# Layer-1 attention scores: two-deep score buffer in PSUM and a new issue order for the score matmuls on TensorE

A Trainium2 kernel in raw Bass, reviewed for correctness before it was run.

## The reference

~~~python
import numpy as np
import jax
import jax.numpy as jnp
def _softmax(x, axis=-1):
    return jax.nn.softmax(x, axis=axis)
def _gelu(x):
    return jax.nn.gelu(x, approximate=True)
def _silu(x):
    return jax.nn.silu(x)
def _sigmoid(x):
    return jax.nn.sigmoid(x)
def _layernorm(x, axis=-1, eps=1e-5):
    m = jnp.mean(x, axis=axis, keepdims=True)
    v = jnp.var(x, axis=axis, keepdims=True)
    return (x - m) / jnp.sqrt(v + eps)
def _scatter_add(tgt, idx, src, axis=0):
    return tgt.at[idx].add(src)
def _segment_sum(src, seg, n):
    return jax.ops.segment_sum(src, seg, n)
kernel_name = 'mk_adj_preln_d2_adj_512_d3a94c'
def setup_inputs(seed: int = 0):
    np.random.seed(seed)
    _w = jnp.asarray
    def _rec_inputs():
        import jax
        import jax.numpy as jnp
        _gk = jax.random.key(seed)
        x = -0.0002928 + 1 * jax.random.normal(jax.random.fold_in(_gk, 1), (128, 128, 512), jnp.float32)
        _a = jax.random.bernoulli(jax.random.fold_in(_gk, 2), 0.125, (128, 128, 128))
        _a = jnp.logical_or(_a, jnp.swapaxes(_a, -1, -2))
        adj = _a
        return x, adj
    x, adj = _rec_inputs()
    def _L0_gnn_setup():
        import jax, jax.numpy as jnp
        import numpy as np
        HEAD_NUM = 8
        THRESHOLD = 0.1
        NEG = -10000000000.0
        COS_EPS = 1e-08
        B, S, D = (8, 1024, 512)
        D_OUT = 512
        key = jax.random.key(seed)
        ks = jax.random.split(key, 12)
        embs = jax.random.normal(ks[0], (B, S, D), dtype=jnp.float32)
        lengths = jax.random.randint(ks[1], (B,), S // 2, S + 1)
        pad = jnp.arange(S)[None, :] >= lengths[:, None]
        score_mask = pad[:, :, None] | pad[:, None, :]
        sc = 1.0 / np.sqrt(D)
        mk = lambda k, shp: jax.random.normal(k, shp, dtype=jnp.float32) * sc
        return {'embs': embs, 'score_mask': score_mask, 'map_w': mk(ks[2], (D, D)), 'map_b': jnp.zeros((D,), jnp.float32), 'q_w': mk(ks[3], (D, D)), 'q_b': jnp.zeros((D,), jnp.float32), 'k_w': mk(ks[4], (D, D)), 'k_b': jnp.zeros((D,), jnp.float32), 'gcn_map_w': mk(ks[5], (D_OUT, D)), 'gcn_map_b': jnp.zeros((D_OUT,), jnp.float32), 'gcn_W': jax.random.normal(ks[6], (D_OUT // HEAD_NUM, D_OUT // HEAD_NUM), dtype=jnp.float32) * (1.0 / np.sqrt(D_OUT // HEAD_NUM))}
    _L0_gnn_all = _L0_gnn_setup()
    _L0_gnn_in = {k: v for k, v in _L0_gnn_all.items() if k in ('map_w', 'map_b', 'q_w', 'q_b', 'k_w', 'k_b', 'gcn_map_w', 'gcn_map_b', 'gcn_W', )}
    del _L0_gnn_all
    def _L1_gnn_setup():
        import jax, jax.numpy as jnp
        import numpy as np
        QUERY_DIM = 512
        HEADS = 4
        DIM_HEAD = 64
        INNER = HEADS * DIM_HEAD
        B, N = (4, 2048)
        key = jax.random.key(seed)
        ks = jax.random.split(key, 6)
        s = 1.0 / np.sqrt(QUERY_DIM)
        x = jax.random.normal(ks[0], (B, N, QUERY_DIM), dtype=jnp.float32)
        adjacency_mask = jax.random.randint(ks[1], (B, N, N), 0, 2) > 0
        Wq = jax.random.normal(ks[2], (QUERY_DIM, INNER), dtype=jnp.float32) * s
        Wk = jax.random.normal(ks[3], (QUERY_DIM, INNER), dtype=jnp.float32) * s
        Wv = jax.random.normal(ks[4], (QUERY_DIM, INNER), dtype=jnp.float32) * s
        Wo = jax.random.normal(ks[5], (INNER, QUERY_DIM), dtype=jnp.float32) * (1.0 / np.sqrt(INNER))
        bo = jnp.zeros((QUERY_DIM,), dtype=jnp.float32)
        return {'x': x, 'adjacency_mask': adjacency_mask, 'Wq': Wq, 'Wk': Wk, 'Wv': Wv, 'Wo': Wo, 'bo': bo}
    _L1_gnn_all = _L1_gnn_setup()
    _L1_gnn_in = {k: v for k, v in _L1_gnn_all.items() if k in ('Wq', 'Wk', 'Wv', 'Wo', 'bo', )}
    del _L1_gnn_all
    return {
        "x": x,
        "adj": adj,
        "L0_gnn_map_w": _L0_gnn_in["map_w"],
        "L0_gnn_map_b": _L0_gnn_in["map_b"],
        "L0_gnn_q_w": _L0_gnn_in["q_w"],
        "L0_gnn_q_b": _L0_gnn_in["q_b"],
        "L0_gnn_k_w": _L0_gnn_in["k_w"],
        "L0_gnn_k_b": _L0_gnn_in["k_b"],
        "L0_gnn_gcn_map_w": _L0_gnn_in["gcn_map_w"],
        "L0_gnn_gcn_map_b": _L0_gnn_in["gcn_map_b"],
        "L0_gnn_gcn_W": _L0_gnn_in["gcn_W"],
        "L1_gnn_Wq": _L1_gnn_in["Wq"],
        "L1_gnn_Wk": _L1_gnn_in["Wk"],
        "L1_gnn_Wv": _L1_gnn_in["Wv"],
        "L1_gnn_Wo": _L1_gnn_in["Wo"],
        "L1_gnn_bo": _L1_gnn_in["bo"],
    }
def reference(x, adj, L0_gnn_map_w, L0_gnn_map_b, L0_gnn_q_w, L0_gnn_q_b, L0_gnn_k_w, L0_gnn_k_b, L0_gnn_gcn_map_w, L0_gnn_gcn_map_b, L0_gnn_gcn_W, L1_gnn_Wq, L1_gnn_Wk, L1_gnn_Wv, L1_gnn_Wo, L1_gnn_bo):
    import jax
    import jax.numpy as jnp
    def _L0_gnn_ref(embs, score_mask, map_w, map_b, q_w, q_b, k_w, k_b, gcn_map_w, gcn_map_b, gcn_W):
        import jax, jax.numpy as jnp
        import numpy as np
        HEAD_NUM = 8
        THRESHOLD = 0.1
        NEG = -10000000000.0
        COS_EPS = 1e-08
        B, S, D = (8, 1024, 512)
        D_OUT = 512
        b, s, d = embs.shape
        h, dk = (HEAD_NUM, d // HEAD_NUM)
        sm = score_mask[:, None, :, :]
        keep = (~sm[..., 0:1]).astype(embs.dtype)
        m = embs @ map_w.T + map_b
        sem = m.reshape(b, s, h, dk).transpose(0, 2, 1, 3)
        norm = jnp.maximum(jnp.linalg.norm(sem, axis=-1, keepdims=True), COS_EPS)
        n = sem / norm
        cos = jnp.einsum('bhsd,bhtd->bhst', n, n)
        cos = cos * (~sm).astype(cos.dtype)
        cos_adj = (cos > THRESHOLD).astype(embs.dtype)
        q = (m @ q_w.T + q_b).reshape(b, s, h, dk).transpose(0, 2, 1, 3)
        k = (m @ k_w.T + k_b).reshape(b, s, h, dk).transpose(0, 2, 1, 3)
        scores = jnp.einsum('bhsd,bhtd->bhst', q, k) / jnp.sqrt(jnp.asarray(dk, embs.dtype))
        scores = jnp.where(sm, NEG, scores)
        p_attn = jax.nn.softmax(scores, axis=-1) * keep
        adj = cos_adj * p_attn
        hk = gcn_map_w.shape[0] // h
        sem_h = (embs @ gcn_map_w.T + gcn_map_b).reshape(b, s, h, hk).transpose(2, 0, 1, 3)
        adj_h = adj.transpose(1, 0, 2, 3)
        Ax = jnp.einsum('hbst,hbtd->hbsd', adj_h, sem_h)
        AxW = Ax @ gcn_W.T
        denom = adj_h.sum(-1, keepdims=True) + 1.0
        out = jax.nn.relu(AxW / denom)
        out = out.transpose(1, 2, 0, 3).reshape(b, s, h * hk)
        return out
    def _L1_gnn_ref(x, adjacency_mask, Wq, Wk, Wv, Wo, bo):
        import jax, jax.numpy as jnp
        import numpy as np
        QUERY_DIM = 512
        HEADS = 4
        DIM_HEAD = 64
        INNER = HEADS * DIM_HEAD
        B, N = (4, 2048)
        scale = DIM_HEAD ** (-0.5)
        def split_heads(t):
            b, n, _ = t.shape
            return t.reshape(b, n, HEADS, DIM_HEAD).transpose(0, 2, 1, 3)
        q = split_heads(x @ Wq)
        k = split_heads(x @ Wk)
        v = split_heads(x @ Wv)
        sim = jnp.einsum('bhid,bhjd->bhij', q, k) * scale
        neg = -jnp.finfo(sim.dtype).max
        sim = jnp.where(adjacency_mask[:, None, :, :], sim, neg)
        attn = jax.nn.softmax(sim, axis=-1)
        out = jnp.einsum('bhij,bhjd->bhid', attn, v)
        out = out.transpose(0, 2, 1, 3).reshape(x.shape[0], x.shape[1], INNER)
        return out @ Wo + bo
    h = jnp.maximum(_layernorm(x, axis=-1), 0.0)
    x = x + _L0_gnn_ref(h, adj, L0_gnn_map_w, L0_gnn_map_b, L0_gnn_q_w, L0_gnn_q_b, L0_gnn_k_w, L0_gnn_k_b, L0_gnn_gcn_map_w, L0_gnn_gcn_map_b, L0_gnn_gcn_W)
    h = jnp.maximum(_layernorm(x, axis=-1), 0.0)
    x = x + _L1_gnn_ref(h, adj, L1_gnn_Wq, L1_gnn_Wk, L1_gnn_Wv, L1_gnn_Wo, L1_gnn_bo)
    return x
_drawn_inputs = setup_inputs
def setup_inputs(seed=0):
    import zlib
    import numpy as np
    out = dict(_drawn_inputs(seed))
    spreads = {'L0_gnn_map_b': (0.0, 0.8),
     'L0_gnn_q_b': (0.0, 0.8),
     'L0_gnn_k_b': (0.0, 0.8),
     'L0_gnn_gcn_map_b': (0.0, 0.295),
     'L1_gnn_bo': (0.0, 0.1)}
    factors = {'L0_gnn_map_w': 6.078, 'L0_gnn_q_w': 7.426, 'L0_gnn_k_w': 7.44}
    for name, (base, spread) in spreads.items():
        noise = np.random.default_rng([zlib.crc32(name.encode()), seed]).standard_normal(out[name].shape)
        drawn = base * np.exp(spread * noise) if base else spread * noise
        out[name] = jnp.asarray(drawn.astype(out[name].dtype))
    for name, factor in factors.items():
        out[name] = (out[name] * factor).astype(out[name].dtype)
    return out
~~~

## The kernel before

This version passed the check below.

Parts that the change does not touch are left out, as marked.

~~~python
from contextlib import ExitStack
import numpy as np
import concourse.bass as bass
from concourse import mybir
from concourse.alu_op_type import AluOpType as ALU
ACT = mybir.ActivationFunctionType
AX_X = mybir.AxisListType.X
F32 = mybir.dt.float32
F32R = mybir.dt.float32r
BF16 = mybir.dt.bfloat16
F16 = mybir.dt.float16
I32 = mybir.dt.int32
U8 = mybir.dt.uint8
P = 128
B, D = 128, 512
KT = D // P
QUAD = 4
GROUPS = B // QUAD
DH = 64
H0, H1 = 8, 4
PAIRS0, PAIRS1 = H0 // 2, H1 // 2
INNER = H1 * DH
KINDS1 = {"q": KT, "k": KT, "v": KT, "o": PAIRS1}
HB = 4
RING = 20
MADE = 2 * QUAD
HELD = MADE + QUAD
VW = DH + 2
F16_SCALE = 2.0 ** 14
H_NORM2 = float(D)
EXPONENT_BITS = 0x7F800000
THRESHOLD = 0.1
SCALE = DH ** -0.5
LN_EPS = 1e-5
NORM_EPS2 = 1e-16
NEG0 = -1e10 / SCALE
FLOAT_MAX = 3.4028234e38
NEG1 = -3.3895e38
RSQRT_SEED = 1597463007.0
NEWTON = 3
THRESHOLD_SCALED = float(np.float32(THRESHOLD)) * F16_SCALE ** 2
EXCLUDED = 3e38
LN_OPS = 5 + 4 * NEWTON
SCALE_STEPS = 6
NORM_OPS = 3 + 4 * NEWTON
BASE = 2
def count(n):
    return BASE + n
def chained(pool, sem, first, total):
    done = [0]
    def link(ins):
# ... lines 52 to 54 left out
        if done[0] < total:
            pool.wait_ge(sem, first + done[0])
    return link
def rsqrt_steps(nc, link, y, v, vh, a, minus_half, three_halves):
# ... lines 59 to 61 left out
    for _ in range(NEWTON):
# ... lines 63 to 65 left out
        link(tt(y, a, y, ALU.mult))
def row_stats(nc, dve, x, st, bn_done, first):
    nc.vector.bn_stats(st[:, 0:6], x).then_inc(bn_done, 1)
    dve.wait_ge(bn_done, first + 1)
    nc.vector.bn_aggr(st[:, 6:8], st[:, 0:6]).then_inc(bn_done, 1)
def layer_norm_factors(nc, pool, bn_done, ln_chain, first_graph, width, ln_st, consts):
# ... lines 72 to 83 left out
    if width == QUAD:
        pool.wait_ge(ln_chain, first + LN_OPS)
        pool.sem_inc(ln_chain, LN_OPS)
def slot(hh):
    return 2 * (hh % 2) + hh // 2
def mask_scores(nc, dve, s_ready, n, masked, scores, mask, negmax):
    dve.wait_ge(s_ready, n)
    for i in range(HB):
        last = nc.vector.tensor_tensor_reduce(masked[:, i], scores[:, i // 2, (i % 2) * P:(i % 2 + 1) * P], mask, -1.0,
                                              FLOAT_MAX, ALU.add, ALU.min, negmax[:, i:i + 1])
    return last
def power_of_two(nc, dve, chain, first, bound2, y, scale, inverse, exponent, least=1e-30):
    nc.vector.tensor_scalar(bound2, bound2, 4.0 * H_NORM2, least, ALU.mult, ALU.max).then_inc(chain, 1)
    dve.wait_ge(chain, first + 1)
    nc.vector.tensor_scalar(y.bitcast(I32), bound2.bitcast(I32), -0.5, RSQRT_SEED, ALU.mult, ALU.add).then_inc(chain, 1)
    dve.wait_ge(chain, first + 2)
    nc.vector.tensor_scalar(y, y, F16_SCALE, None, ALU.mult).then_inc(chain, 1)
    dve.wait_ge(chain, first + 3)
    nc.vector.tensor_tensor(scale.bitcast(I32), y.bitcast(I32), exponent, ALU.bitwise_and).then_inc(chain, 1)
    dve.wait_ge(chain, first + 4)
    nc.vector.reciprocal(inverse, scale).then_inc(chain, 1)
    dve.wait_ge(chain, first + 5)
def column_norms(nc, out, ones, squares, kts):
    for kt in range(kts):
# ... lines 108 to 121 left out
def layer0(nc, next_layer, next_weights, x, adj, map_w, map_wT, map_b, q_wT, q_b, k_wT, k_b, gmap_w, gmap_b, gcn_WT, x1):
    with ExitStack() as ctx:
        def sb(name, shape, dt=F32):
            return ctx.enter_context(nc.sbuf_tensor(name, shape, dt))
        def bank(name):
            return ctx.enter_context(nc.psum_tensor(name, [P, 512], F32))
        def sem(name):
            return ctx.enter_context(nc.semaphore(name))
# ... lines 130 to 179 left out
        o_sb, o_stored = next_layer["o_sb"], next_layer["o_stored"]
        bias_rows = [t[:].rearrange("p h n -> p (h n)") for t in (probs, cprobs)]
        squares = {k: t.rearrange("p s h n -> p (s h n)").bitcast(BF16).rearrange("p (k n) -> p k n", k=KT)
                   for k, t in (("m", cpT[:, 0:2]), ("v", cpT[:, 2:4]), ("q", c16[:].rearrange("p a s h n -> p a (s h) n")), ("k", cpT[:, 0:2]))}
        ps_sc = [ctx.enter_context(nc.psum_tensor(f"ps_sc{n}", [P, 2, 512], F32)) for n in range(2)]
        ps_s = [both[:, :, 0:2 * P] for both in ps_sc]
        ps_c = [both[:, :, 2 * P:] for both in ps_sc]
        ps_av = [bank("ps_av0"), bank("ps_av1")]
# ... lines 188 to 203 left out
        cpT_loaded = [sem(f"cpT_loaded{n}") for n in range(2)]
        pj_ready, s_ready, av_ready = pe_sems = [sem(n) for n in ("pj_ready", "s_ready", "av_ready")]
        relu_done, hhi_done, q_done, k_done, sq_done, nhi_done, exp_done, cph_done, vhi_done = act_sems = [
            sem(n) for n in ("relu_done", "hhi_done", "q_done", "k_done", "sq_done", "nhi_done", "exp_done", "cph_done",
                             "vhi_done")]
        bn_done, sum_done, n_done, epi_chain, hlo_done, m_done, v_done, nlo_done, negmax_done, cp_done, cpl_done = dve_sems = [
            sem(n) for n in ("bn_done", "sum_done", "n_done", "epi_chain", "hlo_done", "m_done", "v_done",
                             "nlo_done", "negmax_done", "cp_done", "cpl_done")]
        mask_ready, res_done, ln_chain, norm_chain, vlo_done = pool_sems = [
            sem(n) for n in ("mask_ready", "res_done", "ln_chain", "norm_chain", "vlo_done")]
# ... lines 214 to 218 left out
        EPI_OPS = 3
# ... lines 220 to 237 left out
        def _(sp):
# ... lines 239 to 263 left out
            def transpose_n(g, j):
                sp.wait_ge(nlo_done, count(QUAD * g + j + 1))
                if g >= 2:
                    sp.wait_ge(s_ready, count(8 * (g - 2) + 2 * j + 2))
                sp.dma_start_transpose(nT[:, g % 2, j], n16[:, j % 2]).then_inc(nT_loaded[j % 2], 16)
            def transpose_p(n):
# ... lines 270 to 329 left out
        def _(pool):
# ... lines 331 to 338 left out
            def convert_mask(t):
                par = t % 2
                pool.wait_ge(mask_loaded[par], 16 * (t // 2 + 1))
                if t >= 2:
                    pool.wait_ge(negmax_done, count(2 * QUAD * (t - 1)))
                    pool.wait_ge(epi_chain, count(EPI_OPS * 2 * QUAD * (t - 1)))
                if t == GROUPS:
                    nc.gpsimd.tensor_scalar(mask[:, par], mask_u8[:, par], -NEG1, NEG1, ALU.mult, ALU.add).then_inc(mask_ready, 1)
                    return
                nc.gpsimd.tensor_scalar(bound[:, par, :], mask_u8[:, par, :, 0], EXCLUDED, THRESHOLD_SCALED, ALU.mult, ALU.add)
                nc.gpsimd.tensor_scalar(mask[:, par], mask_u8[:, par], NEG0, None, ALU.mult).then_inc(mask_ready, 1)
            def head_norms(g, j):
                pool.wait_ge(sum_done, count(QUAD * g + j + 2))
# ... lines 352 to 405 left out
        def _(act):
# ... lines 407 to 417 left out
            def q_copy(g, b):
                act.wait_ge(pj_ready, projected("q", g, b))
                nc.scalar.activation(q_sb[:, g % 2, b], projection_bank("q", g, b)[:], ACT.Identity, bias=qb[:, b:b + 1],
                                     scale=unscale["q"]).then_inc(q_done, 1)
            def k_copy(g, b):
                act.wait_ge(pj_ready, projected("k", g, b))
                nc.scalar.activation(k_sb[:, g % 2, b], projection_bank("k", g, b)[:], ACT.Identity, bias=kb[:, b:b + 1],
                                     scale=unscale["k"]).then_inc(k_done, 1)
            def square(g, j):
# ... lines 427 to 437 left out
            def exps(n):
                u = n % 8
                act.wait_ge(negmax_done, count(n + 1))
                act.wait_ge(cp_done, count(n))
                act.wait_ge(epi_chain, count(EPI_OPS * (n - 3)) if n >= 3 else BASE)
                for hh in range(HB):
                    i = slot(hh)
                    last = nc.scalar.activation(probs[:, i], probs[:, i], ACT.Exp, bias=negmax[:, u % 2, i:i + 1], scale=-1.0,
                                                accum_out=zsum[:, u % 4, hh:hh + 1])
                last.then_inc(exp_done, 1)
# ... lines 448 to 473 left out
            def qk1_copy(c):
                act.wait_ge(qk1_ready, c + 1)
                if c % 2 == 0:
                    nc.scalar.activation(next_layer["q_sb"][:, 0, c // 2], ps_pj[0][:], ACT.Copy,
                                         scale=next_layer["unscale"]["q"]).then_inc(q1_done, 1)
                else:
                    nc.scalar.activation(next_layer["k_sb"][:, 0, c // 2], ps_pj[0][:], ACT.Copy,
                                         scale=next_layer["unscale"]["k"]).then_inc(k1_done, 1)
            def v1_high(j):
# ... lines 483 to 551 left out
        def _(dve):
# ... lines 553 to 580 left out
            def row_max(n):
# ... lines 582 to 584 left out
                dve.wait_ge(cp_done, count(n))
                mask_scores(nc, dve, s_ready, count(n + 1), probs, ps_s[n % 2], mask[:, t % 2, u // 2],
                            negmax[:, u % 2]).then_inc(negmax_done, 1)
            def select_similar(n):
                t, u = divmod(n, 8)
                j = u // 2
                dve.wait_ge(exp_done, count(n + 1))
                nc.vector.scalar_tensor_tensor(cprobs[:].rearrange("p (b h) n -> p b (h n)", b=2), ps_c[n % 2],
                                               bound[:, t % 2, j:j + 1], probs[:].rearrange("p (b h) n -> p b (h n)", b=2),
                                               ALU.is_gt, ALU.mult).then_inc(cp_done, 1)
            def p_low(n):
# ... lines 596 to 598 left out
            def epilogue(n):
                t, u = divmod(n, 8)
                j, half = u // 2, u % 2
                first = count(EPI_OPS * n)
                av = ps_av[n % 2][:].rearrange("p (h n) -> p h n", h=HB)
                den, rec = epi_st[:, 0], epi_st[:, 1]
                dve.wait_ge(av_ready, count(n + 1))
                nc.vector.scalar_tensor_tensor(den, zsum[:, u % 4], v_den[:], av[:, :, DH], ALU.mult,
                                               ALU.add).then_inc(epi_chain, 1)
                dve.wait_ge(epi_chain, first + 1)
                nc.vector.reciprocal(rec, den).then_inc(epi_chain, 1)
                dve.wait_ge(epi_chain, first + 2)
                if half == 0:
                    dve.wait_ge(o_stored[j % 2], BASE + 16 * (2 * t + j // 2))
# ... lines 613 to 766 left out
            epilogue(8 * GROUPS - 1)
        @block.tensor
        def _(pe):
            for s in pe_sems:
                pe.sem_inc(s, BASE)
            def by_channel(kind, g, b, out):
                cols = slice(b * P, (b + 1) * P)
                split_products(nc.tensor, out, lambda k: w_hi[kind][:, k, cols], lambda k: w_lo[kind][:, k, cols],
                               lambda k: hT[:, g % 2, k, :], lambda k: hT[:, g % 2, KT + k, :], KT).then_inc(pj_ready, 1)
            def by_node(kind, g, j, out):
                cols = slice(j * P, (j + 1) * P)
                split_products(nc.tensor, out, lambda k: hT[:, g % 2, k, cols], lambda k: hT[:, g % 2, KT + k, cols],
                               lambda k: w_hi[kind][:, k, :], lambda k: w_lo[kind][:, k, :], KT).then_inc(pj_ready, 1)
            def project_m(g, j):
# ... lines 781 to 805 left out
            def project_k(g, b):
# ... lines 807 to 812 left out
                by_channel("k", g, b, projection_bank("k", g, b)[:])
            def scores(n):
                t, u = divmod(n, 8)
                j, half = u // 2, u % 2
                cols = slice(j * P, (j + 1) * P)
                if u < 2:
                    pe.wait_ge(q_done, count(QUAD * t + 2 * u + 2))
                    pe.wait_ge(k_done, count(QUAD * t + 2 * u + 2))
                if half == 0:
                    pe.wait_ge(nT_loaded[j % 2], 16 * (2 * t + j // 2 + 1))
                pe.wait_ge(negmax_done, count(n - 1))
                pe.wait_ge(cp_done, count(n - 1))
                for pl in range(2):
                    pr = 2 * half + pl
                    for b in range(2):
                        rows = slice(DH * b, DH * b + DH)
                        nc.tensor.matmul(ps_s[n % 2][:, b, pl * P:(pl + 1) * P], q_sb[rows, t % 2, pr, cols], k_sb[rows, t % 2, pr, cols],
                                         start=True, stop=True)
                for pl in range(2):
                    pr = 2 * half + pl
                    for i, (x_part, y_part) in enumerate(((0, 0), (0, 1), (1, 0))):
                        for b in range(2):
                            rows = slice(DH * b, DH * b + DH)
                            mm = nc.tensor.matmul(ps_c[n % 2][:, b, pl * P:(pl + 1) * P], nT[rows, t % 2, j, KT * x_part + pr],
                                                  nT[rows, t % 2, j, KT * y_part + pr], start=(i == 0), stop=(i == 2))
                mm.then_inc(s_ready, 1)
            def weigh_values(n):
                t, u = divmod(n, 8)
# ... lines 841 to 844 left out
                for hh in range(HB):
                    hd = HB * half + hh
                    for i, (probs_part, v_part) in enumerate(((0, v_hi), (0, v_lo), (1, v_hi))):
                        mm = nc.tensor.matmul(ps_av[n % 2][:, hh * P:hh * P + VW], cpT[:, n % 4, HB * probs_part + slot(hh)],
                                              v_part[:, t % 2, j, hd * VW:(hd + 1) * VW], start=(i == 0), stop=(i == 2))
                mm.then_inc(av_ready, 1)
            def norms(n, kind):
                pe.wait_ge(squares_done, n + 1)
                column_norms(nc, ps_norm[kind], ones[:], squares[kind], KT).then_inc(norm_ready, 1)
            def product(kind, kt):
# ... lines 855 to 857 left out
                out = ps_sc[0][:, n % 2]
                rows = slice(kt * P, (kt + 1) * P)
                if kind == "v":
                    for pr in range(PAIRS0):
                        mm = nc.tensor.matmul(out[:, pr * P:(pr + 1) * P], raw_g[:, pr, rows], gw_bd, start=True, stop=True)
                else:
                    rhs = raw_q if kind == "q" else raw_k
                    for mk in range(KT):
                        mm = nc.tensor.matmul(out, raw_map[:, mk, rows], rhs[:, mk, :], start=(mk == 0), stop=(mk == KT - 1))
                mm.then_inc(prep_mm, 1)
            def bias_columns(n, kind):
                pe.wait_ge(scale_chain, SCALE_STEPS * n + 1)
                pe.wait_ge(bias_chain[kind], KT)
                for kt in range(KT):
                    mm = nc.tensor.matmul(ps_bias[kind][:, kt:kt + 1], bias_rows[n][:, kt * P:(kt + 1) * P], ones_col[:],
                                          start=True, stop=True)
                mm.then_inc(bias_ready["q"] if kind == "q" else bias_chain["k"], 1)
            pe.wait_ge(s_ident, 2)
            norms(0, "m")
# ... lines 877 to 880 left out
            pe.wait_ge(vb_chain, 1)
            for pr in range(PAIRS0):
                mm = nc.tensor.matmul(ps_pj[1][:, pr * P:(pr + 1) * P], gb_rows[:, pr, :], gw_bd, start=True, stop=True)
            mm.then_inc(vb_ready, 1)
            pe.wait_ge(prep_lo, 1)
            project_m(0, 0)
# ... lines 887 to 915 left out
            pe.wait_ge(prep_done, 1)
            scores(0)
            def weight1_norms(t, u):
                kind1, n1, stage1 = weight1(t)
# ... lines 920 to 929 left out
            def project_qk1(c):
                if c == 0:
# ... lines 932 to 934 left out
                    pe.wait_ge(q_done, count(QUAD * GROUPS))
                    pe.wait_ge(s_ready, count(8 * (GROUPS - 1)))
                elif c % 2:
                    pe.wait_ge(q1_done, c // 2 + 1)
# ... lines 939 to 941 left out
                w1_hi, w1_lo_parts = next_layer["w_hi"][kind], next_layer["w_lo"][kind]
                cols = slice((c // 2) * P, (c // 2 + 1) * P)
                split_products(nc.tensor, ps_pj[0][:], lambda k: w1_hi[:, k, cols], lambda k: w1_lo_parts[:, k, cols],
                               lambda k: hT[:, 0, k, :], lambda k: hT[:, 0, KT + k, :], KT).then_inc(qk1_ready, 1)
            def project_v1(j):
                if j == 0:
                    pe.wait_ge(k_done, count(QUAD * GROUPS))
                else:
                    pe.wait_ge(vlo1_done, j)
                cols = slice(j * P, (j + 1) * P)
                split_products(nc.tensor, ps_pj[1][:, 0:INNER], lambda k: hT[:, 0, k, cols], lambda k: hT[:, 0, KT + k, cols],
                               lambda k: next_layer["w_hi"]["v"][:, k, :], lambda k: next_layer["w_lo"]["v"][:, k, :],
                               KT).then_inc(vp1_ready, 1)
            def group(t):
                for u in range(8):
# ... lines 957 to 959 left out
                    else:
                        project_q(t + 1, u - QUAD)
                    scores(n + 1)
                    weight1_norms(t, u)
                    if u < QUAD:
# ... lines 965 to 970 left out
            def last_group(t):
                for u in range(8):
                    n = 8 * t + u
                    if u < 7:
                        scores(n + 1)
                    if u < QUAD:
                        project_qk1(u)
# ... lines 978 to 985 left out
def layer1(nc, prepared, x1, adj, bo, out):
    with ExitStack() as ctx:
        def sb(name, shape, dt=F32):
            return ctx.enter_context(nc.sbuf_tensor("l1_" + name, shape, dt))
        def bank(name):
            return ctx.enter_context(nc.psum_tensor("l1_" + name, [P, 512], F32))
        def sem(name):
            return ctx.enter_context(nc.semaphore("l1_" + name))
        w_hi, w_lo, unscale = prepared["w_hi"], prepared["w_lo"], prepared["unscale"]
        bo_rows = sb("bo_rows", [P, D])
        q_sb, k_sb, v_hi, v_lo, hT = (prepared[name] for name in ("q_sb", "k_sb", "v_hi", "v_lo", "hT"))
        h16 = sb("h16", [P, 2, 2 * D], F16)
        xg = prepared["xg"]
# ... lines 999 to 1001 left out
        consts = prepared["consts"]
        mask_u8, mask = prepared["mask_u8"], prepared["mask"]
        negmax = sb("negmax", [P, 2, HB])
        zsum = sb("zsum", [P, 2, HB])
        rec = sb("rec", [P, HB])
        probs = sb("probs", [P, HB, P])
        nprobs = sb("nprobs", [P, HB, P])
        p16 = sb("p16", [P, 2, 2, HB, P], F16)
# ... lines 1010 to 1015 left out
        ps_s = ctx.enter_context(nc.psum_tensor("l1_ps_s", [P, 2, 512], F32))
# ... lines 1017 to 1026 left out
        pT_loaded = [sem(f"pT_loaded{n}") for n in range(2)]
        qk_ready, vp_ready, s_ready, av_ready, o_ready = pe_sems = [
            sem(n) for n in ("qk_ready", "vp_ready", "s_ready", "av_ready", "o_ready")]
        relu_done, hhi_done, q_done, k_done, vhi_done, exp_done, phi_done, ahi_done = act_sems = [
            sem(n) for n in ("relu_done", "hhi_done", "q_done", "k_done", "vhi_done", "exp_done", "phi_done", "ahi_done")]
        hlo_done, vlo_done, negmax_done, rec_done, np_done, plo_done, alo_done, out_done = dve_sems = [
            sem(n) for n in ("hlo_done", "vlo_done", "negmax_done", "rec_done", "np_done", "plo_done", "alo_done", "out_done")]
        mask_ready, res_ready = pool_sems = [sem("mask_ready"), sem("res_ready")]
        adjt = adj.rearrange("(g j) p d -> g p j d", j=QUAD)
# ... lines 1036 to 1042 left out
        def _(sp):
# ... lines 1044 to 1074 left out
            for n in range(B):
                t = n // QUAD
                first = n + 9 < B and (n + 9) % QUAD
                if first:
                    transpose_h(n + 9)
                transpose_p(n)
                if n + 9 < B and not first:
                    transpose_h(n + 9)
                if n + 17 < B:
# ... lines 1084 to 1096 left out
        def _(pool):
# ... lines 1098 to 1101 left out
            def convert_mask(t):
                pool.wait_ge(mask_loaded[t % 2], 16 * (t // 2 + 1))
                if t >= 2:
                    pool.wait_ge(negmax_done, count(QUAD * (t - 1)))
                nc.gpsimd.tensor_scalar(mask[:, t % 2], mask_u8[:, t % 2], -NEG1, NEG1, ALU.mult, ALU.add).then_inc(mask_ready, 1)
            def factors(i):
                layer_norm_factors(nc, pool, bn_done, ln_chain, i, QUAD, ln_st, consts)
# ... lines 1109 to 1137 left out
        def _(act):
# ... lines 1139 to 1150 left out
            def qk_copy(i):
                g, c = divmod(i, QUAD)
                act.wait_ge(qk_ready, count(i + 1))
                if c % 2 == 0:
                    nc.scalar.activation(q_sb[:, g % 2, c // 2], ps_pj[0][:], ACT.Copy, scale=unscale["q"]).then_inc(q_done, 1)
                else:
                    nc.scalar.activation(k_sb[:, g % 2, c // 2], ps_pj[0][:], ACT.Copy, scale=unscale["k"]).then_inc(k_done, 1)
            def v_high(i):
                act.wait_ge(vp_ready, count(i + 1))
# ... lines 1160 to 1162 left out
            def exps(n):
                act.wait_ge(negmax_done, count(n + 1))
                act.wait_ge(np_done, count(n))
                for hh in range(HB):
                    last = nc.scalar.activation(probs[:, hh], probs[:, hh], ACT.Exp, bias=negmax[:, n % 2, hh:hh + 1], scale=-1.0,
                                                accum_out=zsum[:, n % 2, hh:hh + 1])
                last.then_inc(exp_done, 1)
# ... lines 1170 to 1172 left out
                nc.scalar.activation(p16[:, n % 2, 0], nprobs[:], ACT.Copy, scale=F16_SCALE).then_inc(phi_done, 1)
            def aT_high(n):
                act.wait_ge(av_ready, count(n + 1))
                act.wait_ge(o_ready, count(n - 1))
                nc.scalar.activation(aT_hi[:, n % 2], ps_av[n % 2][:, 0:PAIRS1 * P].rearrange("p (k n) -> p k n", k=PAIRS1), ACT.Copy,
                                     scale=1.0 / F16_SCALE).then_inc(ahi_done, 1)
            exps(0)
            p_high(0)
            relu(MADE)
            h_high(MADE)
            relu(MADE + 1)
            h_high(MADE + 1)
            for n in range(B - QUAD):
                qk_copy(n + QUAD)
                if n + 10 < B:
                    relu(n + 10)
                    h_high(n + 10)
                exps(n + 1)
                v_high(n + QUAD)
                if n >= 2:
                    aT_high(n - 2)
                p_high(n + 1)
            for n in range(B - QUAD, B - 1):
                exps(n + 1)
                p_high(n + 1)
                aT_high(n - 2)
            for i in range(B - 3, B):
                aT_high(i)
        @block.vector
        def _(dve):
            for s, made in ((bn_done, 2 * HELD), (hlo_done, MADE), (vlo_done, QUAD), (negmax_done, 0), (rec_done, 0), (np_done, 0),
                            (plo_done, 0), (alo_done, 0), (out_done, 0)):
                dve.sem_inc(s, count(made))
            def stats(i):
                loaded, value = row_loaded(i)
                dve.wait_ge(loaded, value)
                row_stats(nc, dve, row(i), ln_st[:, i % (2 * QUAD)], bn_done, count(2 * i))
            def v_low(i):
                dve.wait_ge(vhi_done, count(i + 1))
                at = (slice(None), i // QUAD % 2, i % QUAD)
                nc.vector.tensor_tensor(v_lo[at], ps_pj[1][:, 0:INNER], v_hi[at], ALU.subtract).then_inc(vlo_done, 1)
            def row_max(n):
                if n % QUAD == 0:
                    dve.wait_ge(mask_ready, count(n // QUAD + 1))
                dve.wait_ge(np_done, count(n))
                mask_scores(nc, dve, s_ready, count(n + 1), probs, ps_s, mask[:, n // QUAD % 2, n % QUAD],
                            negmax[:, n % 2]).then_inc(negmax_done, 1)
            def normalise(n):
                dve.wait_ge(exp_done, count(n + 1))
                nc.vector.reciprocal(rec[:], zsum[:, n % 2]).then_inc(rec_done, 1)
                dve.wait_ge(rec_done, count(n + 1))
                nc.vector.tensor_tensor(nprobs[:], probs[:], rec[:].unsqueeze(2).to_broadcast([P, HB, P]),
                                        ALU.mult).then_inc(np_done, 1)
            def p_low(n):
                dve.wait_ge(phi_done, count(n + 1))
                nc.vector.scalar_tensor_tensor(p16[:, n % 2, 1], nprobs[:], F16_SCALE, p16[:, n % 2, 0], ALU.mult,
                                               ALU.subtract).then_inc(plo_done, 1)
            def aT_low(n):
                dve.wait_ge(ahi_done, count(n + 1))
                nc.vector.scalar_tensor_tensor(aT_lo[:, n % 2], ps_av[n % 2][:, 0:PAIRS1 * P].rearrange("p (k n) -> p k n", k=PAIRS1),
                                               1.0 / F16_SCALE, aT_hi[:, n % 2], ALU.mult, ALU.subtract).then_inc(alo_done, 1)
            def add_residual(n):
                dve.wait_ge(o_ready, count(n + 1))
                dve.wait_ge(res_ready, count(n + 1))
                if n >= 4:
                    dve.wait_ge(out_stored[n % 4], 16 * (n // 4))
                nc.vector.scalar_tensor_tensor(out_sb[:, n % 4], ps_o[n % 2][:], unscale["o"], xres[:, n % 4], ALU.mult,
                                               ALU.add).then_inc(out_done, 1)
            row_max(0)
            normalise(0)
            p_low(0)
            for i in range(HELD, 15):
                stats(i)
            for n in range(B - QUAD):
                if n >= 4:
                    add_residual(n - 4)
                row_max(n + 1)
                if n + 15 < B:
                    stats(n + 15)
                normalise(n + 1)
                v_low(n + QUAD)
                if n >= 2:
                    aT_low(n - 2)
                p_low(n + 1)
            row_max(B - 3)
            for n in range(B - QUAD, B - 1):
                add_residual(n - 4)
                normalise(n + 1)
                if n + 2 < B:
                    row_max(n + 2)
                p_low(n + 1)
                aT_low(n - 2)
            for i in range(B - 5, B - 2):
                add_residual(i)
                aT_low(i + 2)
            add_residual(B - 2)
            add_residual(B - 1)
        @block.tensor
        def _(pe):
            for s, made in ((qk_ready, QUAD), (vp_ready, QUAD), (s_ready, 0), (av_ready, 0), (o_ready, 0)):
                pe.sem_inc(s, count(made))
            def project_qk(i):
                g, c = divmod(i, QUAD)
                if c == 0:
                    for b in range(2):
                        pe.wait_ge(hT_loaded[b], 16 * (2 * g + 2))
                if c % 2 == 0:
                    pe.wait_ge(k_done, count(2 * g + c // 2))
                else:
                    pe.wait_ge(q_done, count(2 * g + c // 2 + 1))
                kind = "qk"[c % 2]
                cols = slice((c // 2) * P, (c // 2 + 1) * P)
                split_products(nc.tensor, ps_pj[0][:], lambda k: w_hi[kind][:, k, cols], lambda k: w_lo[kind][:, k, cols],
                               lambda k: hT[:, g % 2, k, :], lambda k: hT[:, g % 2, KT + k, :], KT).then_inc(qk_ready, 1)
            def project_v(i):
                g, j = divmod(i, QUAD)
                pe.wait_ge(vlo_done, count(i))
                cols = slice(j * P, (j + 1) * P)
                split_products(nc.tensor, ps_pj[1][:, 0:INNER], lambda k: hT[:, g % 2, k, cols], lambda k: hT[:, g % 2, KT + k, cols],
                               lambda k: w_hi["v"][:, k, :], lambda k: w_lo["v"][:, k, :], KT).then_inc(vp_ready, 1)
            def scores(n):
                g, j = divmod(n, QUAD)
                cols = slice(j * P, (j + 1) * P)
                if j == 0:
                    pe.wait_ge(q_done, count(2 * g + 2))
                    pe.wait_ge(k_done, count(2 * g + 2))
                pe.wait_ge(negmax_done, count(n))
                for pr in range(PAIRS1):
                    for b in range(2):
                        rows = slice(DH * b, DH * b + DH)
                        mm = nc.tensor.matmul(ps_s[:, b, pr * P:(pr + 1) * P], q_sb[rows, g % 2, pr, cols], k_sb[rows, g % 2, pr, cols],
                                              start=True, stop=True)
                mm.then_inc(s_ready, 1)
            def weigh_values(n):
                g, j = divmod(n, QUAD)
                pe.wait_ge(pT_loaded[n % 2], 16 * (n // 2 + 1))
                pe.wait_ge(alo_done, count(n - 1))
                pe.wait_ge(vlo_done, count(n + 1))
                for pr in range(PAIRS1):
                    for i, (v_part, p_part) in enumerate(((v_hi, 0), (v_hi, 1), (v_lo, 0))):
                        for b in range(2):
                            hh = 2 * pr + b
                            mm = nc.tensor.matmul(ps_av[n % 2][DH * b:DH * b + DH, pr * P:(pr + 1) * P],
                                                  v_part[:, g % 2, j, hh * DH:(hh + 1) * DH],
                                                  pT[:, n % 4, HB * p_part + slot(hh)], start=(i == 0), stop=(i == 2))
                mm.then_inc(av_ready, 1)
            def project_out(n):
                pe.wait_ge(alo_done, count(n + 1))
                pe.wait_ge(out_done, count(n - 1))
                split_products(nc.tensor, ps_o[n % 2][:], lambda k: aT_hi[:, n % 2, k, :], lambda k: aT_lo[:, n % 2, k, :],
                               lambda k: w_hi["o"][:, k, :], lambda k: w_lo["o"][:, k, :], PAIRS1).then_inc(o_ready, 1)
            scores(0)
            for n in range(B - QUAD):
                project_qk(n + QUAD)
                if n >= 4:
                    project_out(n - 4)
                scores(n + 1)
                project_v(n + QUAD)
                if n >= 2:
                    weigh_values(n - 2)
            for n in range(B - QUAD, B - 1):
                scores(n + 1)
                project_out(n - 4)
                weigh_values(n - 2)
            project_out(B - 5)
            weigh_values(B - 3)
            project_out(B - 4)
            weigh_values(B - 2)
            project_out(B - 3)
            weigh_values(B - 1)
            project_out(B - 2)
            project_out(B - 1)
def build(nc, ap):
    x1 = nc.dram_tensor("x1_scratch", (B, P, D), F32, kind="Internal").ap()
    with ExitStack() as ctx:
        def sb(name, shape, dt=F32):
            return ctx.enter_context(nc.sbuf_tensor(name, shape, dt))
        def sem(name):
            return ctx.enter_context(nc.semaphore(name))
        room = sb("room", [P, 2 * KT * D + 2 * KT * 2 * D])
        keys = 2 * KT * D
        v_hi, v_lo = (sb(f"l1_v_{part}", [P, 2, QUAD, INNER], F16) for part in ("hi", "lo"))
        parts = room[:, 2 * keys:].bitcast(F16).rearrange("p (n c) -> p n c", n=8)
        w_st = sb("l1_w_st", [P, 4, 4])
        prepared = {
            "room": room,
            "hT": sb("hT", [P, 2, 2 * KT, QUAD * P], F16),
            "xg": sb("xg", [P, QUAD, D]),
            "ln_st": sb("ln_st", [P, 2 * QUAD, 12]),
            "consts": sb("consts", [P, 4, 2 * H0]),
            "mask_u8": sb("mask_u8", [P, 2, QUAD, P], U8),
            "mask": sb("mask", [P, 2, QUAD, P], BF16),
            "xres": sb("xres", [P, 2, D]),
            "o_sb": sb("o_sb", [P, 2, D]),
            "o_stored": [sem(f"o_stored{n}") for n in range(2)],
            "q_sb": room[:, 0:2 * PAIRS1 * D].rearrange("p (g b n) -> p g b n", g=2, b=PAIRS1),
            "k_sb": room[:, keys:keys + 2 * PAIRS1 * D].rearrange("p (g b n) -> p g b n", g=2, b=PAIRS1),
            "v_hi": v_hi,
            "v_lo": v_lo,
            "w_st": w_st,
            "unscale": {kind: w_st[:, n, 3:4] for n, kind in enumerate("qkvo")},
            "w_hi": {kind: parts[:, n].rearrange("p (k c) -> p k c", k=KINDS1[kind]) for n, kind in enumerate("qkvo")},
            "w_lo": {kind: parts[:, 4 + n].rearrange("p (k c) -> p k c", k=KINDS1[kind]) for n, kind in enumerate("qkvo")},
            "raw": v_hi[:].rearrange("p g j n -> p (g j n)").bitcast(F32),
            "squares": v_lo[:, 0].rearrange("p j n -> p (j n)").bitcast(BF16),
        }
        layer0(nc, prepared, [ap["wq"], ap["wk"], ap["wv"], ap["wo"]], ap["x"], ap["adj"], ap["map_w"], ap["map_wT"], ap["map_b"], ap["q_wT"], ap["q_b"], ap["k_wT"], ap["k_b"],
               ap["gmap_w"], ap["gmap_b"], ap["gcn_WT"], x1)
        layer1(nc, prepared, x1, ap["adj"], ap["bo"], ap["out"])
def kernel(x, adj, L0_gnn_map_w, L0_gnn_map_b, L0_gnn_q_w, L0_gnn_q_b, L0_gnn_k_w, L0_gnn_k_b, L0_gnn_gcn_map_w,
# ... lines 1383 to 1393 left out
    ap = {k[3:]: nc.dram_tensor(k, a.shape, mybir.dt.from_np(a.dtype), kind="ExternalInput").ap() for k, a in arrays.items()}
    ap["out"] = nc.dram_tensor("out", (B, P, D), F32, kind="ExternalOutput").ap()
# ... lines 1396 to 1399 left out
~~~

## The change

Layer 1 used only columns 0–255 of each of its two score banks, so TensorE could not begin the next node's scores until VectorE had finished the row maximum of the current one. The change uses the other half of each bank as a second buffer, chosen by `n % 2`, and relaxes the reuse wait by one node. TensorE then issues the scores of two nodes back to back on odd trips, so it stops for VectorE less often. The tail loop is adjusted so that every node is still scored exactly once.

~~~diff
--- before.py
+++ after.py
@@ -1214,9 +1214,10 @@
             def row_max(n):
                 if n % QUAD == 0:
                     dve.wait_ge(mask_ready, count(n // QUAD + 1))
                 dve.wait_ge(np_done, count(n))
-                mask_scores(nc, dve, s_ready, count(n + 1), probs, ps_s, mask[:, n // QUAD % 2, n % QUAD],
+                mask_scores(nc, dve, s_ready, count(n + 1), probs, ps_s[:, :, n % 2 * 2 * P:(n % 2 + 1) * 2 * P],
+                            mask[:, n // QUAD % 2, n % QUAD],
                             negmax[:, n % 2]).then_inc(negmax_done, 1)
             def normalise(n):
                 dve.wait_ge(exp_done, count(n + 1))
                 nc.vector.reciprocal(rec[:], zsum[:, n % 2]).then_inc(rec_done, 1)
@@ -1295,13 +1296,14 @@
                 cols = slice(j * P, (j + 1) * P)
                 if j == 0:
                     pe.wait_ge(q_done, count(2 * g + 2))
                     pe.wait_ge(k_done, count(2 * g + 2))
-                pe.wait_ge(negmax_done, count(n))
+                pe.wait_ge(negmax_done, count(n - 1))
                 for pr in range(PAIRS1):
                     for b in range(2):
                         rows = slice(DH * b, DH * b + DH)
-                        mm = nc.tensor.matmul(ps_s[:, b, pr * P:(pr + 1) * P], q_sb[rows, g % 2, pr, cols], k_sb[rows, g % 2, pr, cols],
+                        first = (2 * (n % 2) + pr) * P
+                        mm = nc.tensor.matmul(ps_s[:, b, first:first + P], q_sb[rows, g % 2, pr, cols], k_sb[rows, g % 2, pr, cols],
                                               start=True, stop=True)
                 mm.then_inc(s_ready, 1)
             def weigh_values(n):
                 g, j = divmod(n, QUAD)
@@ -1325,14 +1327,19 @@
             for n in range(B - QUAD):
                 project_qk(n + QUAD)
                 if n >= 4:
                     project_out(n - 4)
-                scores(n + 1)
+                if n == 0:
+                    scores(1)
+                if n % 2:
+                    scores(n + 1)
+                    scores(n + 2)
                 project_v(n + QUAD)
                 if n >= 2:
                     weigh_values(n - 2)
             for n in range(B - QUAD, B - 1):
-                scores(n + 1)
+                if n > B - QUAD:
+                    scores(n + 1)
                 project_out(n - 4)
                 weigh_values(n - 2)
             project_out(B - 5)
             weigh_values(B - 3)
~~~

## The check

The check is the build for the chip, then a run in the instruction-level simulator with its race detector on. The run must end, and the outputs must be finite and agree with the reference within bounds. The ways it can end:

A. it passes
B. a data race: two accesses to the same memory (SBUF, PSUM or DRAM) that nothing orders, a PSUM bank conflict among them
C. a semaphore race: a wait that different increments can meet, or an increment or clear that is not ordered with a wait and can change what the wait sees
D. deadlock or hang: instructions wait on each other for ever, whether the build finds the cycle, the simulator stops, or the run times out
E. NaN or inf turns up in an output or on the way
F. wrong values: finite, but they differ from the reference by more than the check allows
G. a read of memory that was never written or still holds another tile's data, or an access out of bounds
H. the build refuses the kernel: no space, an operand or instruction that the hardware rules do not allow, or a check of the builder such as low-precision accumulation
I. the chip stops the program with an error

## The review, before the run

**Coverage of `scores`.** Node 0 is issued before the loop and node 1 at n = 0. Odd n from 1 to 123 gives the pairs (2,3) to (124,125). The tail skips n = 124, then issues 126 and 127. Each node appears once and in order, so `s_ready` still reaches `count(n + 1)` after node n.

**Deadlock.** The strictest new wait is `scores(n + 2)` at odd n, on `negmax_done >= count(n + 1)`, which is `row_max(n)`. That needs `scores(n)`, issued two trips earlier (on trip 0 for n = 1). The VectorE and ScalarE steps ahead of `row_max(n)` need only TensorE work up to trip n-1. The old code had the same wait on trip n. In the tail, `scores(126)` needs `row_max(124)` and `scores(127)` needs `row_max(125)`. Both can be reached.

**q_sb and k_sb.** Only even nodes can have j == 0. At n = 4g-1, `project_qk(4g+3)` has already been issued on that trip, and the q/k waits cover the whole group. The paired odd node is in the same group. Scores move earlier, so overwriting q/k two groups later gets no closer.

**Indices.** `(n % 2) * 256` to `+256` matches `first = (2 * (n % 2) + pr) * P`. `mask_scores` reads `[b, pr]` with i = 2b + pr, which agrees with `slot`. The maximum column is 512, the end of the bank.

**Bytes of one half.** `scores(n)` overwrites what `row_max(n-2)` read, and `count(n - 1)` covers exactly that.

**Accumulate bits.** Every score matmul has `start=True, stop=True`. Clearing the bank's bits leaves the other half's data alone, and no group is open there.

**Semaphores.** `s_ready` is still incremented only by TensorE and `negmax_done` only by VectorE, both in order.

**The doubtful place: the bank.** `ps_s` is `[P, 2, 512]` fp32, so each `b` is one whole 2 KiB bank. Both halves of the double buffer lie in the same two banks, on all 128 partitions. The Trainium skill's "PSUM — Partial Sum Buffer" says that a TensorE write and a VectorE read of one bank and quadrant collide even at disjoint columns. They must therefore be ordered by bank. The old `pe.wait_ge(negmax_done, count(n))` gave that order; `count(n - 1)` does not.

- `scores(1)` waits only for `count(0)`, the starting value. `row_max(0)` waits only for `scores(0)`. Nothing orders the write of columns 256–511 against the read of columns 0–255.
- At n = 1, `scores(2)` waits for `row_max(0)`, while `row_max(1)` may still be reading. The other waits on that path (`k_done`, `q_done`, `vlo_done`, `alo_done` among them) do not imply `row_max(n)`. Only when n+1 is a multiple of 4 does the `k_done` wait imply it, through `exps(n)`.
- On every odd trip `row_max(n + 1)` is released by `scores(n + 1)`, just as TensorE starts `scores(n + 2)` in the same banks. No semaphore orders these two.

The last pair is also likely to overlap in time. On trip n, VectorE runs `add_residual(n - 4)`, which waits for `project_out(n - 4)`, the TensorE step just before the two score calls. VectorE needs roughly 0.7 µs for that 512-column operation and then wants `row_max(n + 1)`. If the score matmuls run as multi-pass fp32, the eight of them probably take longer than that, so the read meets `scores(n + 2)`.

Layer 0 avoids this by giving each parity its own `ps_sc` tensor, hence its own banks. In layer 1 the visible indexing suggests that `ps_s`, `ps_pj`, `ps_av` and `ps_o` already use all eight banks.

**Least trust:** `pe.wait_ge(negmax_done, count(n - 1))` with both halves in one bank. The change could pass only if conflicts are judged by bytes alone.

Chances: A 14%, B 79%, C 1%, D 2%, E 1%, F 1%, G 1%, H 0.5%, I 0.5%.

Forecast: B

## The result

The version failed with a data race.

~~~text
PsumBankConflict: PSUM bank conflict (core 0): DVE READ(l1_ps_s) and the earlier PE WRITE(l1_ps_s) both use PSUM bank 0, partitions 0-31, and nothing orders them: the earlier instruction is PE instruction #13517 and engine DVE is only synchronized with PE instructions through #13502. Two engines may not access one 2048-byte PSUM bank within the same 32-partition quadrant at the same time, reads included and whether or not their bytes overlap (here partitions 0-127 on PE and 0-127 on DVE): the bank is one single-ported RAM per partition and the hardware does not arbitrate. On trn2 the NEFF runs to completion and NRT reports TRAINIUM_NC_ERROR_TYPE_PSUM_COLLISION (NRT_EXEC_COMPLETED_WITH_ERR, code 1004), a colliding read can return corrupted data and a colliding Activation or DVE write is mostly dropped; measured for every pairing of a PE write, an Activation read or write and a DVE read or write in one block, clean across quadrants and across banks. Order the two with a semaphore wait, or put them on different banks. (neuron-cc's scheduler fences such pairs, in a pass concourse does not run; Tile serializes the accesses to each PSUM bank.)
Prior Instruction I-43213 :  PE Matmult out=[dt.float32@l1_ps_s_set+384:[[1024, 128], [1, 128]]] in=[dt.float32@room_set+4736:[[12288, 64], [1, 128]], dt.float32@room_set+640:[[12288, 64], [1, 128]]] start_tensor_calc=True stop_tensor_calc=True tile_size=(64, 128) tile_position=(0, 0) 
Current Instruction I-40140 : DVE TENSOR_TENSOR_REDUCE_ADD_MIN wait:S[l1_s_ready]>=3 out=[dt.float32@l1_probs_set:[[512, 128], [1, 128]], dt.float32@l1_negmax_set:[[8, 128], [1, 1]]] in=[dt.float32@l1_ps_s_set:[[1024, 128], [1, 128]], dt.bfloat16@mask_set:[[1024, 128], [1, 128]], 340282340000000000000000000000000000000, -1] isa_opcode=174 verify=True op_name=TENSOR_TENSOR_REDUCE_ADD_MIN rd1_en=True subdim=0 shape=CustomDveShape.TTSS imm2=0.0 row=1 perf_max=0 stateful=False 
~~~

## The repair

A later version passed the same check. Against the failing version:

~~~diff
--- before.py
+++ after.py
@@ -1209,19 +1209,20 @@
                 row_stats(nc, dve, row(i), ln_st[:, i % (2 * QUAD)], bn_done, count(2 * i))
             def v_low(i):
                 dve.wait_ge(vhi_done, count(i + 1))
                 at = (slice(None), i // QUAD % 2, i % QUAD)
                 nc.vector.tensor_tensor(v_lo[at], ps_pj[1][:, 0:INNER], v_hi[at], ALU.subtract).then_inc(vlo_done, 1)
             def row_max(n):
                 if n % QUAD == 0:
                     dve.wait_ge(mask_ready, count(n // QUAD + 1))
                 dve.wait_ge(np_done, count(n))
-                mask_scores(nc, dve, s_ready, count(n + 1), probs, ps_s[:, :, n % 2 * 2 * P:(n % 2 + 1) * 2 * P],
+                paired = n % 2 == 0 and 2 <= n < B - 2
+                mask_scores(nc, dve, s_ready, count(n + 2 if paired else n + 1), probs, ps_s[:, :, n % 2 * 2 * P:(n % 2 + 1) * 2 * P],
                             mask[:, n // QUAD % 2, n % QUAD],
                             negmax[:, n % 2]).then_inc(negmax_done, 1)
             def normalise(n):
                 dve.wait_ge(exp_done, count(n + 1))
                 nc.vector.reciprocal(rec[:], zsum[:, n % 2]).then_inc(rec_done, 1)
                 dve.wait_ge(rec_done, count(n + 1))
                 nc.vector.tensor_tensor(nprobs[:], probs[:], rec[:].unsqueeze(2).to_broadcast([P, HB, P]),
                                         ALU.mult).then_inc(np_done, 1)
             def p_low(n):
@@ -1285,25 +1286,25 @@
                 cols = slice((c // 2) * P, (c // 2 + 1) * P)
                 split_products(nc.tensor, ps_pj[0][:], lambda k: w_hi[kind][:, k, cols], lambda k: w_lo[kind][:, k, cols],
                                lambda k: hT[:, g % 2, k, :], lambda k: hT[:, g % 2, KT + k, :], KT).then_inc(qk_ready, 1)
             def project_v(i):
                 g, j = divmod(i, QUAD)
                 pe.wait_ge(vlo_done, count(i))
                 cols = slice(j * P, (j + 1) * P)
                 split_products(nc.tensor, ps_pj[1][:, 0:INNER], lambda k: hT[:, g % 2, k, cols], lambda k: hT[:, g % 2, KT + k, cols],
                                lambda k: w_hi["v"][:, k, :], lambda k: w_lo["v"][:, k, :], KT).then_inc(vp_ready, 1)
-            def scores(n):
+            def scores(n, second=False):
                 g, j = divmod(n, QUAD)
                 cols = slice(j * P, (j + 1) * P)
                 if j == 0:
                     pe.wait_ge(q_done, count(2 * g + 2))
                     pe.wait_ge(k_done, count(2 * g + 2))
-                pe.wait_ge(negmax_done, count(n - 1))
+                pe.wait_ge(negmax_done, count(n if not second else n - 1))
                 for pr in range(PAIRS1):
                     for b in range(2):
                         rows = slice(DH * b, DH * b + DH)
                         first = (2 * (n % 2) + pr) * P
                         mm = nc.tensor.matmul(ps_s[:, b, first:first + P], q_sb[rows, g % 2, pr, cols], k_sb[rows, g % 2, pr, cols],
                                               start=True, stop=True)
                 mm.then_inc(s_ready, 1)
             def weigh_values(n):
                 g, j = divmod(n, QUAD)
@@ -1326,19 +1327,19 @@
             scores(0)
             for n in range(B - QUAD):
                 project_qk(n + QUAD)
                 if n >= 4:
                     project_out(n - 4)
                 if n == 0:
                     scores(1)
                 if n % 2:
                     scores(n + 1)
-                    scores(n + 2)
+                    scores(n + 2, True)
                 project_v(n + QUAD)
                 if n >= 2:
                     weigh_values(n - 2)
             for n in range(B - QUAD, B - 1):
                 if n > B - QUAD:
                     scores(n + 1)
                 project_out(n - 4)
                 weigh_values(n - 2)
             project_out(B - 5)
~~~

## Which parts matter

Each of these was run through the same check:

- only the part of the repair at lines 1218 to 1218 (from `mask_scores(nc, dve, s_ready, count(n + 1), probs, ps_s[:, :, n % 2 * `) of the failing version: failed with a data race, as before
- only the part of the repair at lines 1294 to 1294 (from `def scores(n):`) of the failing version: failed with a data race, as before
- the repair without its part at lines 1218 to 1218 (from `mask_scores(nc, dve, s_ready, count(n + 1), probs, ps_s[:, :, n % 2 * `) of the failing version: failed with a data race, as before
- the repair without its part at lines 1300 to 1300 (from `pe.wait_ge(negmax_done, count(n - 1))`) of the failing version: failed with a data race, as before
- the repair without its part at lines 1335 to 1335 (from `scores(n + 2)`) of the failing version: deadlocked ("DeadlockException: Deadlock detected! / simulate(): machine quiescent with 64 timeline(s) still parked — deadlock: /   core 0 I-34071: parked on SemWait { wait: SyncWait { sync_type: semaphore, id: 228, ant_name: Some("l1_plo_done"), wait_mode: sem_ge_imm, wait_value: Some(5), wait_reg: None }, receive_overhead_ns: 0 }")

## Why

`ps_s` is declared `nc.psum_tensor("l1_ps_s", [P, 2, 512], F32)`, so each `b` fills one 2 KiB bank. The failing version put both halves of its double buffer in the same two banks and relaxed the reuse wait to `pe.wait_ge(negmax_done, count(n - 1))`. That wait protects the bytes of one half. It does not order a write of one half against a read of the other, and the two share a bank on all 128 partitions.

The message can be counted out.

- **The read.** It waits for `l1_s_ready` >= 3. With `BASE = 2`, that is `count(n + 1)` at n = 0, so it is `row_max(0)`. Its input offset 0 makes it the first reduction, i = 0.
- **The write.** It goes to offset 384 of `l1_ps_s`. From `first = (2 * (n % 2) + pr) * P`, 384 means an odd node with pr = 1, b = 0. Its operands sit at `room` +640, and at +4736, which is 4096 + 640. 640 = 512 + 128 gives g even, j = 1. Nodes 1, 9 and so on fit, but node 9 needs `negmax_done` at `count(8)`, so this is `scores(1)`.
- **The gap.** #13502 to #13517 is 15 instructions. Twelve matmuls of `project_qk(4)` and then the third of `scores(1)` make 15, if `split_products` issues three per k. Its body is not shown.

`scores(1)` waits for `negmax_done` >= `count(0)` = 2, the starting value. `row_max(0)` waits for `scores(0)` and not for `scores(1)`. No order exists either way, and the detector says so.

The repair removes this from two sides.

- **Between pairs.** `count(n if not second else n - 1)` makes the first node of a pair, and nodes 1, 126 and 127, wait for the previous node's `row_max`. `scores(1)` now waits for value 3, after `row_max(0)`. Without this line the race returned.
- **Inside a pair.** On odd trips `scores(n + 2, True)` follows `scores(n + 1)` with no further wait: its value, `count(n + 1)`, has already been met. So `row_max` of the even node must wait for both, through `count(n + 2 if paired else n + 1)`. Without this the race returned. With only this it also remained, because `scores(1)` against `row_max(0)` is untouched.
- **The argument `True`.** It orders nothing new; it avoids a cycle. Without it, TensorE at n = 1 issues `scores(2)` and then reaches the wait of `scores(3)`, `negmax_done` >= `count(3)` = 5, before those matmuls. That value comes from `row_max(2)`. VectorE reaches the wait of `row_max(2)`, `s_ready` >= `count(4)` = 6, before its reductions, and that value comes from the end of `scores(3)`. Each waits for the other. The run deadlocked, and the printed waiter on `l1_plo_done` >= 5 fits: 5 is `p_low(2)`, which follows `row_max(2)` on VectorE.

The new signature `def scores(n, second=False)` does nothing alone, and its run failed as before.

This is a cure and not a silencing. Both nodes of a pair are written before either is read, and both are read before the next pair is written. The range `2 <= n < B - 2` matches the pairs (2,3) to (124,125). The repair gives up scoring one node while another is being read; what remains is back-to-back issue. The waits are semaphore waits on real completions.

Not settled: which pair each failing part run reported, since only "as before" is given; why `row_max(0)` came after `scores(1)`; and whether the repair is faster than the original. A repair with only the change to the `negmax_done` wait in place was not run.

## On a chip

Yes, whenever the two accesses overlap in time: the Trainium skill's "PSUM — Partial Sum Buffer" reports that a TensorE write and a VectorE read of one bank and quadrant raise `PSUM_COLLISION` (status 1004) even at disjoint columns, and that colliding reads mostly get wrong data. That could corrupt the row maximum and the masked scores. That the two overlap at this kernel's timing on a chip is not shown by any run.

## The review in hindsight

The forecast was right. The deciding step was to read `[P, 2, 512]` fp32 as two whole banks, and then to ask for order by bank after byte order had already been found sound: "The old `pe.wait_ge(negmax_done, count(n))` gave that order; `count(n - 1)` does not." Its first bullet, `scores(1)` against `row_max(0)`, is the pair in the message. Its third, `row_max(n + 1)` against `scores(n + 2)` on odd trips, is the order that the `paired` wait supplies, and the race returned without that wait.

One weak spot: the review called the odd-trip pair "also likely to overlap in time", using a guess about multi-pass fp32 matmul time ("probably take longer than that"). The message turns on missing order ("nothing orders them"), and the pair it names is the earlier one at node 0. The timing paragraph was not needed for the forecast.

## What to carry to other kernels

When a PSUM buffer is split into halves to double-buffer it, count banks as well as bytes: two halves of one 2 KiB bank, in the same 32-partition quadrant, still need TensorE's write and VectorE's read ordered. Relaxing a reuse wait by one trip can keep the bytes in order and still leave the bank unordered, so check whether the halves share a bank and what then orders the two engines. If two producers are issued back to back into one bank and quadrant, with no wait for a consumer between them, a first consumer on another engine must wait for both. The second producer must then not wait for that consumer, or the two deadlock.
